# A change to a kernel

A Trainium2 kernel in Tile for eight cores. Each change is traced through the code before it is run; then its result is given, and at the end why.

## The inputs

From the reference program:

~~~python
kernel_name = 'mk_macaron_d1_jaxref_r8_ae27de'
~~~

The reference program's inputs, by name, type and shape, before any split over the cores:

~~~text
L0_attn_hidden_states: bfloat16 [4, 256, 512]
L0_attn_Wqkv: bfloat16 [512, 544]
L0_attn_Wo: bfloat16 [512, 512]
L0_ffn_router_w: bfloat16 [512, 16]
L0_ffn_router_b: bfloat16 [16]
L0_ffn_router_bias: bfloat16 [16]
L0_ffn_ew1: bfloat16 [16, 512, 128]
L0_ffn_eb1: bfloat16 [16, 128]
L0_ffn_ew2: bfloat16 [16, 512, 128]
L0_ffn_eb2: bfloat16 [16, 128]
L0_ffn_ew3: bfloat16 [16, 128, 512]
L0_ffn_eb3: bfloat16 [16, 512]
L0_ffn_sw1: bfloat16 [512, 256]
L0_ffn_sb1: bfloat16 [256]
L0_ffn_sw2: bfloat16 [512, 256]
L0_ffn_sb2: bfloat16 [256]
L0_ffn_sw3: bfloat16 [256, 512]
L0_ffn_sb3: bfloat16 [512]
~~~

## The kernel

This version passes the check below. Lines that stand in the diff are not repeated here, as marked.

~~~python
import numpy as np
import concourse.bass as bass
from concourse import mybir
from concourse.libnrt import PhysicalAddress, logical_to_physical_core_id
from concourse.kernels.custom_comms.operand import get_peer_info
BF = mybir.dt.bfloat16
F32 = mybir.dt.float32
I32 = mybir.dt.int32
ACT = mybir.ActivationFunctionType
# ... lines 10 to 51 stand in the diff
def kernel(tc, ins, outs):
# ... lines 53 to 80 stand in the diff
        nc.scalar.dma_start(out=rbias[:], in_=i["router_bias"].unsqueeze(0).to_broadcast([128, 16]))
        brow = cst.tile([36, 128], BF, name="brow")
        nc.scalar.dma_start(out=brow[0:16, :], in_=i["eb1"][:])
# ... lines 84 to 89 stand in the diff
        nc.sync.dma_start(out=sw2[:], in_=i["sw2"].rearrange("(p c) n -> p c n", c=4))
        sw3 = cst.tile([128, 2, 512], BF, name="sw3")
        nc.sync.dma_start(out=sw3[:], in_=i["sw3"].rearrange("(c p) n -> p c n", c=2))
        b3 = cst.tile([17, 512], BF, name="b3")
        nc.sync.dma_start(out=b3[0:16, :], in_=i["eb3"][:])
        nc.sync.dma_start(out=b3[16:17, :], in_=i["sb3"].unsqueeze(0))
# ... lines 96 to 111 stand in the diff
        def load_slot(s, e):
            d = bass.ds(e, 1)
            nc.sync.dma_start(out=s1[s][:].unsqueeze(1), in_=i["ew1"][d].rearrange("e (p c) n -> p e c n", c=4))
            nc.sync.dma_start(out=s2[s][:].unsqueeze(1), in_=i["ew2"][d].rearrange("e (p c) n -> p e c n", c=4))
            nc.sync.dma_start(out=s3[s][:].unsqueeze(1), in_=i["ew3"][d].rearrange("e p n -> p e n"))
        ones_r = cst.tile([1, 128], BF, name="ones_r")
# ... lines 118 to 123 stand in the diff
        nc.scalar.activation(warm[:], mhalf[0:1, :], ACT.Exp)
        wqe = cst.tile([128, 4, 8, 4, 32], BF, name="wqe")
        wke = cst.tile([128, 4, 4, 32], BF, name="wke")
        nc.vector.memset(wqe[:], 0.0)
        nc.vector.memset(wke[:], 0.0)
        def expand_weights():
# ... lines 130 to 142 stand in the diff
            bp = ps_a.tile([128, 36], BF, name="bp", tag="a")
# ... lines 144 to 150 stand in the diff
            nc.vector.bn_aggr(out=mv[:], in_=st[:])
            rstd = wk.tile([128, 1], F32, name="rstd")
            ve = wk.tile([128, 1], F32, name="ve")
            nc.vector.tensor_scalar(ve[:], mv[:, 1:2], 1e-5, None, ALU.add)
            nc.gpsimd.tensor_tensor(rstd[:], ve[:], mhalf[:], ALU.pow)
            xn = wk.tile([128, 512], BF, name="xn")
            nc.vector.tensor_scalar(xn[:], xt, mv[:, 0:1], rstd[:], ALU.subtract, ALU.mult)
            tp = ps_a.tile([128, 4, 128], BF, name="tp", tag="a")
# ... lines 159 to 177 stand in the diff
                hmm(hp, lambda c: sw1[:, c, 128 * sh:128 * sh + 128], lambda c: sw2[:, c, 128 * sh:128 * sh + 128])
                shp.append(hp)
            nmax = wk.tile([128, 1], F32, name="nmax")
            nc.vector.tensor_reduce(nmax[:], lg[:], AX.X, ALU.max, negate=True)
            ex = wk.tile([128, 16], F32, name="ex")
            sm = wk.tile([128, 1], F32, name="sm")
            nc.scalar.activation(ex[:], lg[:], ACT.Exp, bias=nmax[:], scale=1.0, accum_out=sm[:])
            rs = wk.tile([128, 1], F32, name="rs")
            nc.vector.reciprocal(rs[:], sm[:])
            sc = wk.tile([128, 16], F32, name="sc")
            nc.vector.scalar_tensor_tensor(sc[:], ex[:], rs[:], rbias[:], ALU.mult, ALU.add)
            gm = wk.tile([128, 8], F32, name="gm")
            nc.gpsimd.memset(gm[:, 4:8], -1e30)
            nc.vector.tensor_reduce(gm[:, 0:4], sc[:].rearrange("t (g e) -> t g e", g=4), AX.X, ALU.max)
            g8 = wk.tile([128, 8], F32, name="g8")
            nc.vector.max(g8[:], gm[:])
            pen = wk.tile([128, 4], F32, name="pen")
            nc.vector.tensor_scalar(pen[:], gm[:, 0:4], g8[:, 1:2], -1e30, ALU.is_lt, ALU.mult)
            ms = wk.tile([128, 16], F32, name="ms")
            nc.vector.tensor_tensor(
                ms[:].rearrange("t (g e) -> t g e", g=4),
                sc[:].rearrange("t (g e) -> t g e", g=4),
                pen[:].unsqueeze(2).to_broadcast([128, 4, 4]),
                ALU.add,
            )
            m8 = wk.tile([128, 8], F32, name="m8")
# ... lines 204 to 210 stand in the diff
            k8 = wk.tile([1, 8], F32, name="k8")
            nc.vector.max(k8[:], key[:])
            a8 = wk.tile([1, 8], F32, name="a8")
            nc.vector.tensor_scalar(a8[:], k8[:], 16.0, -16.0, ALU.is_ge, ALU.mult)
            ei = wk.tile([1, 12], I32, name="ei")
            nc.vector.tensor_tensor(ei[:, 0:6], a8[:, 0:6], k8[:, 0:6], ALU.add)
            nc.vector.tensor_copy(ei[:, 6:8], k8[:, 4:8:2])
            eng = [ENG.Activation, ENG.PE, ENG.DVE, ENG.SP, ENG.Pool]
            why = "values are built in 0..31 by the kernel from clamped counts"
            _, ev = nc.values_load_multi_w_load_instructions(ei[0:1, 0:8], engines=eng, min_val=0, max_val=31, skip_runtime_bounds_check_because=why)
            E = [nc.s_assert_within(v, 0, 15, skip_runtime_bounds_check_because=why) for v in ev[0:6]]
            if not resident:
                for s in range(6):
                    load_slot(s, E[s])
            gate = wk.tile([128, 17], BF, name="gate")
            nc.gpsimd.memset(gate[:, 16:17], 1.0)
            nc.vector.scalar_tensor_tensor(gate[:, 0:16], ms[:], m8[:, 1:2], sc[:], ALU.is_ge, ALU.mult)
            def act(hp, b1, b1h, b2, g, w3t, start):
                s = wk.tile([128, 128], F32, name="s", bufs=3)
                nc.scalar.activation(s[:], hp[:, 0:128], ACT.Tanh, bias=b1h, scale=0.5)
                u = wk.tile([128, 128], F32, name="u", bufs=3)
                h = wk.tile([128, 128], BF, name="h", bufs=3)
                if g is not None:
                    nc.vector.scalar_tensor_tensor(u[:], s[:], 1.0, g, ALU.add, ALU.mult)
                else:
                    nc.vector.tensor_scalar(u[:], s[:], 1.0, None, ALU.add)
                nc.vector.scalar_tensor_tensor(u[:], hp[:, 128:256], b2, u[:], ALU.add, ALU.mult)
                nc.vector.scalar_tensor_tensor(h[:], hp[:, 0:128], b1, u[:], ALU.add, ALU.mult)
                nc.tensor.matmul(y, h[:], w3t, start=start, stop=False)
            for sh in range(2):
                act(shp[sh], bT[:, 16 + sh:17 + sh], bTh[:, 16 + sh:17 + sh], bT[:, 34 + sh:35 + sh], None, sw3[:, sh, :], sh == 0)
            def expert(s, e):
                d = bass.ds(e, 1)
                hp = ps_a.tile([128, 384], F32, name="hp", tag="a")
                if resident:
                    hmm(hp, lambda c: w1[:, d, c, :].squeeze(1), lambda c: w2[:, d, c, :].squeeze(1))
                else:
                    hmm(hp, lambda c: s1[s][:, c, :], lambda c: s2[s][:, c, :])
                nc.tensor.matmul(hp[:, 256:384], gate[:, d].to_broadcast([128, 128]), ident, start=True, stop=True)
                act(hp, bT[:, d], bTh[:, d], bT[:, bass.ds(e + 18, 1)], hp[:, 256:384],
                    w3[:, d, :].squeeze(1) if resident else s3[s][:], False)
            for s in range(4):
                expert(s, E[s])
            with tc.If(ev[6] >= 16):
                kk = wk.tile([1, 16], F32, name="kk")
                nc.vector.match_replace(kk[:], k8[:], key[:], -1.0)
                k8b = wk.tile([1, 8], F32, name="k8b")
                nc.vector.max(k8b[:], kk[:])
                nc.vector.tensor_tensor(ei[:, 8:10], a8[:, 6:8], k8[:, 6:8], ALU.add)
                nc.vector.tensor_copy(ei[:, 10:11], k8b[:, 0:1])
                _, ev2 = nc.values_load_multi_w_load_instructions(ei[0:1, 8:11], engines=eng, min_val=0, max_val=31, skip_runtime_bounds_check_because=why)
                E2 = [nc.s_assert_within(v, 0, 15, skip_runtime_bounds_check_because=why) for v in ev2[0:2]]
                if not resident:
                    for s in range(2):
                        load_slot(6 + s, E2[s])
                for s in range(4, 6):
                    expert(s, E[s])
                with tc.If(ev[7] >= 16):
                    for s in range(2):
                        expert(6 + s, E2[s])
                    with tc.If(ev2[2] >= 16):
                        a8b = wk.tile([1, 8], F32, name="a8b")
                        nc.vector.tensor_scalar(a8b[:], k8b[:], 16.0, -16.0, ALU.is_ge, ALU.mult)
                        eib = wk.tile([1, 8], I32, name="eib")
                        nc.vector.tensor_tensor(eib[:], a8b[:], k8b[:], ALU.add)
                        with tc.For_i(0, 8, 1) as it:
                            _, (e,) = nc.values_load_multi_w_load_instructions(eib[0:1, bass.ds(it, 1)], engines=eng, min_val=0, max_val=15, skip_runtime_bounds_check_because=why)
# ... lines 278 to 384 stand in the diff
                if me != 0:
                    pa = PhysicalAddress.from_phys(logical_to_physical_core_id(base, arm.node_id_4), node_id=arm.node_id_4)
                    pi = get_peer_info(arm.pa, pa)
                    cc.remote_dma(every[:, me, :], yo[:], remote_sem=s_y, **_peer(pi))
                else:
                    n = 0
                    for m in range(1, 8):
# ... lines 392 to 398 stand in the diff
~~~

## The check

Each version is built for the chip and then run in the instruction-level simulator with its race detector on. The run must end, and the outputs must be finite and agree with the reference within bounds. A version can fail by a data race, a semaphore race, a deadlock, NaN or inf, wrong values, a read of memory that it has not written, or a refusal by the build. The simulator fills memory that was never written with NaN and refuses most reads of bytes that still belong to an earlier tile. Tile gives a tile its slot at its first write; tiles of one tag take their slots in the order in which the code first writes them, while other ready work may be reordered; a deadlock over slots is found when the kernel is built.

## Change 1, to the kernel above

~~~diff
--- before.py
+++ after.py
@@ -10,42 +10,58 @@
 ALU = mybir.AluOpType
 AX = mybir.AxisListType
 ENG = mybir.EngineType
-NEG = -30000.0
-RES = False
+NEG = -1.0e30
+BIG = 3.0e38
+QMAX = 3.3
+KMAX = 0.57
+OKMIN = 128
 def input_shard_spec():
-    return {"L0_attn_hidden_states": (("core_a", "core_b"), "hbm", None)}
+    return {"L0_attn_hidden_states": (("core_a", "core_b"), None, None)}
 def _bf(a):
     import ml_dtypes
     return np.asarray(a, dtype=np.float32).astype(ml_dtypes.bfloat16)
 def _consts():
     slopes = (2.0 ** -0.25) ** np.arange(1, 33, dtype=np.float64)
+    n = np.arange(128)
     qc = np.zeros((2, 8, 128), np.float32)
-    kown = np.zeros((2, 128), np.float32)
-    ksend = np.zeros((2, 2, 128), np.float32)
+    kc = np.zeros((2, 2, 128), np.float32)
     for g in range(4):
         b = 32 * g
         for c in range(8):
-            s = np.float32(slopes[g * 8 + c])
+            s = np.float32(slopes[c * 4 + g])
             hi = np.float32(_bf(s)); mid = np.float32(_bf(s - hi)); lo = np.float32(_bf(s - hi - mid))
             qc[0, c, b + 16], qc[0, c, b + 17], qc[0, c, b + 18] = hi, mid, lo
             qc[1, c, b + 19] = -hi
-            qc[0, c, b + 20] = 1.0
-        kown[0, b + 16:b + 19] = 1.0
-        kown[1, b + 19] = 1.0
-        for par in range(2):
-            ksend[par, 0, b + 16:b + 19] = 1.0
-            ksend[par, 1, b + 16:b + 19] = -128.0
-            ksend[par, 1, b + 19] = 1.0
-            ksend[par, 1, b + 20] = NEG if par == 1 else 0.0
-    rows = np.stack([np.arange(128), np.ones(128)]).astype(np.float32)
-    qrows = np.stack([np.ones(128), np.arange(128)]).astype(np.float32)
-    small = np.concatenate([qc.reshape(2, 1024), kown, rows, qrows], axis=1)
+        for r in range(2):
+            kc[r, 0, b + 16:b + 19] = 1.0
+            kc[r, 1, b + 16:b + 19] = r
+            kc[r, 1, b + 19] = 1.0
+    krows = np.stack([2 * n, np.ones(128)]).astype(np.float32)
+    small = np.zeros((8, 896), np.float32)
+    for c4 in range(4):
+        for q in range(2):
+            small[2 * c4 + q, 0:128] = qc[q, c4]
+            small[2 * c4 + q, 128:256] = qc[q, 4 + c4]
+            small[2 * c4 + q, 256 + 128 * c4:384 + 128 * c4] = (np.ones(128), n + np.where(n < 64, 63, 127))[q]
+    small[0:2, 768:896] = krows
     ident = np.eye(128, dtype=np.float32)
-    j = np.arange(128)
-    mask = np.where(j[:, None] <= j[None, :], 0.0, NEG).astype(np.float32)
-    big = np.concatenate([ident, mask], axis=1)
-    iota16 = np.tile(np.arange(16, dtype=np.float32)[None], (1, 1))
-    return _bf(small), _bf(ksend.reshape(4, 128)), _bf(big), iota16
+    clip = np.zeros((2, 128, 2, 64), np.float32)
+    add = np.full((2, 128, 4, 64), NEG, np.float32)
+    j = np.arange(64)
+    for r in range(2):
+        own = j[:, None] <= j[None, :]
+        oth = (j[:, None] <= j[None, :]) if r == 1 else (j[:, None] < j[None, :])
+        clip[r, :, 0] = np.concatenate([own, oth]) * BIG
+        clip[r, :, 1] = np.concatenate([oth, own]) * BIG
+        for col, (first, isown) in enumerate(((0, 1), (0, 0), (64, 0), (64, 1))):
+            kp = 2 * (first + j) + (r if isown else 1 - r)
+            add[r, :, col, :] = np.where(kp[None, :] <= 2 * n[:, None] + r, 0.0, NEG)
+    iota16 = np.arange(16, dtype=np.float32)[None]
+    lim = np.full((128, 4), 1000.0, np.float32)
+    lim[n % 32 < 16] = [QMAX, -QMAX, KMAX, -KMAX]
+    lim[:, 1::2] = -lim[:, 0::2]
+    return (_bf(small), _bf(kc.reshape(4, 128)), _bf(ident), _bf(clip.reshape(256, 128)),
+            _bf(add.reshape(256, 256)), iota16, lim)
 def _peer(pi):
     pid, rid, mask = (getattr(pi, f) for f in ("peer_pid", "peer_routing_id", "peer_dma_mask"))
     return dict(pid=pid, routing_id=rid, dma_engine_mask=mask)
@@ -53,28 +69,25 @@
     nc = tc.nc
     i = {k.replace("L0_ffn_", "").replace("L0_attn_", ""): v[:] for k, v in ins.items()}
     out = outs[0][:]
-    small_np, ksend_np, big_np, iota_np = _consts()
-    small_d = nc.inline_tensor(small_np, name="c_small")
-    ksend_d = nc.inline_tensor(ksend_np, name="c_ksend")
-    big_d = nc.inline_tensor(big_np, name="c_big")
-    iota_d = nc.inline_tensor(iota_np, name="c_iota")
+    small_d, kc_d, ident_d, clip_d, add_d, iota_d, lim_d = (
+        nc.inline_tensor(a, name=f"c_{n}") for n, a in zip(("small", "kc", "ident", "clip", "add", "iota", "lim"), _consts()))
     pid_sp = nc.sync.partition_id()
     from contextlib import ExitStack
     with ExitStack() as es:
         P = lambda name, bufs=1, **k: es.enter_context(tc.tile_pool(name=name, bufs=bufs, **k))
         cst = P("cst")
         wk = P("wk", 2)
-        ps_a = P("ps_a", 3, space=bass.MemoryType.PSUM)
+        ps_a = P("ps_a", 5, space=bass.MemoryType.PSUM)
+        ps_w = P("ps_w", 1, space=bass.MemoryType.PSUM)
         ps_y = P("ps_y", 1, space=bass.MemoryType.PSUM)
-        ps_s = P("ps_s", 2, space=bass.MemoryType.PSUM)
         x_in = cst.tile([128, 512], BF, name="x_in")
-        nc.sync.dma_start(out=x_in[:], in_=i["hidden_states"][0])
-        big = cst.tile([128, 256], BF, name="big")
-        nc.scalar.dma_start(out=big[:], in_=big_d[:])
-        ident = big[:, 0:128]
-        maskt = big[:, 128:256]
+        par = pid_sp % 2
+        nc.sync.dma_start(out=x_in[:].unsqueeze(1), in_=i["hidden_states"][0].rearrange("(i r) n -> i r n", r=2)[:, bass.ds(par, 1), :])
+        ident_t = cst.tile([128, 128], BF, name="ident_t")
+        nc.scalar.dma_start(out=ident_t[:], in_=ident_d[:])
+        ident = ident_t[:]
         rw = cst.tile([128, 4, 16], BF, name="rw")
-        nc.sync.dma_start(out=rw[:], in_=i["router_w"].rearrange("(p c) e -> p c e", c=4))
+        nc.scalar.dma_start(out=rw[:], in_=i["router_w"].rearrange("(p c) e -> p c e", c=4))
         rb = cst.tile([1, 16], BF, name="rb")
         nc.scalar.dma_start(out=rb[:], in_=i["router_b"].unsqueeze(0))
         rbias = cst.tile([128, 16], BF, name="rbias")
@@ -84,6 +97,8 @@
         nc.scalar.dma_start(out=brow[16:18, :], in_=i["sb1"].rearrange("(e n) -> e n", n=128))
         nc.scalar.dma_start(out=brow[18:34, :], in_=i["eb2"][:])
         nc.scalar.dma_start(out=brow[34:36, :], in_=i["sb2"].rearrange("(e n) -> e n", n=128))
+        lim = cst.tile([128, 4], F32, name="lim")
+        nc.scalar.dma_start(out=lim[:], in_=lim_d[:])
         sw1 = cst.tile([128, 4, 256], BF, name="sw1")
         nc.sync.dma_start(out=sw1[:], in_=i["sw1"].rearrange("(p c) n -> p c n", c=4))
         sw2 = cst.tile([128, 4, 256], BF, name="sw2")
@@ -96,16 +111,24 @@
         wqkv = cst.tile([128, 4, 544], BF, name="wqkv")
         nc.sync.dma_start(out=wqkv[:], in_=i["Wqkv"].rearrange("(p c) n -> p c n", c=4))
         wo = cst.tile([128, 4, 512], BF, name="wo")
-        small = cst.tile([2, 1408], BF, name="small")
+        small = cst.tile([8, 896], BF, name="small")
         nc.sync.dma_start(out=small[:], in_=small_d[:])
-        ksend = cst.tile([2, 128], BF, name="ksend")
-        par = pid_sp % 2
-        nc.sync.dma_start(out=ksend[:], in_=ksend_d[bass.ds(par * 2, 2), :])
+        kc = cst.tile([2, 128], BF, name="kc")
+        nc.sync.dma_start(out=kc[:], in_=kc_d[bass.ds(par * 2, 2), :])
         iota = cst.tile([1, 16], F32, name="iota")
         nc.sync.dma_start(out=iota[:], in_=iota_d[:])
+        clip = cst.tile([128, 2, 64], BF, name="clip")
+        nc.sync.dma_start(out=clip[:].rearrange("p c q -> p (c q)"), in_=clip_d[bass.ds(par * 128, 128), :])
+        addm = cst.tile([128, 256], BF, name="addm")
         w1 = cst.tile([128, 16, 4, 128], BF, name="w1")
         w2 = cst.tile([128, 16, 4, 128], BF, name="w2")
         w3 = cst.tile([128, 16, 512], BF, name="w3")
+        def load_experts(a, b):
+            s = slice(a, b)
+            nc.sync.dma_start(out=w1[:, s], in_=i["ew1"][s].rearrange("e (p c) n -> p e c n", c=4))
+            nc.sync.dma_start(out=w2[:, s], in_=i["ew2"][s].rearrange("e (p c) n -> p e c n", c=4))
+            nc.sync.dma_start(out=w3[:, s], in_=i["ew3"][s].rearrange("e p n -> p e n"))
+        load_experts(0, 4)
         s1 = [cst.tile([128, 4, 128], BF, name=f"s1_{s}") for s in range(9)]
         s2 = [cst.tile([128, 4, 128], BF, name=f"s2_{s}") for s in range(9)]
         s3 = [cst.tile([128, 512], BF, name=f"s3_{s}") for s in range(9)]
@@ -118,6 +141,8 @@
         nc.vector.memset(ones_r[:], 1.0)
         ones = cst.tile([128, 128], BF, name="ones")
         nc.vector.memset(ones[:], 1.0)
+        zeros = cst.tile([128, 272], BF, name="zeros")
+        nc.gpsimd.memset(zeros[:], 0.0)
         mhalf = cst.tile([128, 1], F32, name="mhalf")
         nc.vector.memset(mhalf[:], -0.5)
         warm = cst.tile([1, 1], F32, name="warm")
@@ -130,13 +155,20 @@
             for k in range(4):
                 nc.gpsimd.tensor_copy(
                     wqe[:, k, :, :, 0:16],
-                    wqkv[:, k, 0:512].rearrange("p (g c d) -> p c g d", g=4, c=8),
+                    wqkv[:, k, 0:512].rearrange("p (c g d) -> p c g d", g=4, c=8),
                 )
             for g in range(4):
                 nc.gpsimd.tensor_scalar(wke[:, :, g, 0:16], wqkv[:, :, 512:528], 0.25, None, ALU.mult)
         every = cst.tile([128, 8, 512], BF, name="every")
-        kv_in = cst.tile([128, 144], BF, name="kv_in")
-        kv_out = cst.tile([128, 144], BF, name="kv_out")
+        kxu = cst.tile([128, 288], BF, name="kxu")
+        nc.gpsimd.memset(kxu[:], 0.0)
+        kx = cst.tile([128, 288], BF, name="kx")
+        kv_out = cst.tile([128, 160], BF, name="kv_out")
+        pb = [cst.tile([128, 8, 128], BF, name=f"pb{n}") for n in range(4)]
+        for t in pb:
+            nc.gpsimd.memset(t[:, :, 0:64], 0.0)
+        vo = cst.tile([128, 2, 17], BF, name="vo")
+        nc.gpsimd.memset(vo[:, :, 16:17], 1.0)
         bT = cst.tile([128, 36], F32, name="bT")
         bTh = cst.tile([128, 18], F32, name="bTh")
         def bias_columns():
@@ -144,7 +176,7 @@
             nc.tensor.transpose(bp[:], brow[:], ident[0:36, 0:36])
             nc.vector.tensor_copy(bT[:], bp[:])
             nc.vector.tensor_scalar(bTh[:], bp[:, 0:18], 0.5, None, ALU.mult)
-        def layernorm_T(xt, tag):
+        def layernorm_T(xt, wrap=False):
             st = wk.tile([128, 6], F32, name="st")
             nc.vector.bn_stats(out=st[:], in_=xt)
             mv = wk.tile([128, 2], F32, name="mv")
@@ -159,19 +191,21 @@
             v = xn[:].rearrange("t (p c) -> t c p", c=4)
             for c in range(4):
                 nc.tensor.transpose(tp[:, c, :], v[:, c, :], ident)
-            xT = wk.tile([128, 4, 128], BF, name="xT")
-            nc.vector.tensor_copy(xT[:, 0:2, :], tp[:, 0:2, :])
-            nc.scalar.copy(xT[:, 2:4, :], tp[:, 2:4, :])
+            xT = wk.tile([128, 4, 192], BF, name="xT")
+            nc.vector.tensor_copy(xT[:, 0:2, 0:128], tp[:, 0:2, :])
+            nc.scalar.copy(xT[:, 2:4, 0:128], tp[:, 2:4, :])
+            if wrap:
+                nc.vector.tensor_copy(xT[:, :, 128:192], tp[:, :, 0:64])
             return xT
         def ffn(xT, y, resident):
-            lg = ps_a.tile([128, 16], F32, name="lg", tag="a")
+            lg = ps_w.tile([128, 16], F32, name="lg", tag="w")
             nc.tensor.matmul(lg[:], ones_r[:], rb[:], start=True, stop=False)
             for c in range(4):
-                nc.tensor.matmul(lg[:], xT[:, c, :], rw[:, c, :], start=False, stop=(c == 3))
+                nc.tensor.matmul(lg[:], xT[:, c, 0:128], rw[:, c, :], start=False, stop=(c == 3))
             def hmm(hp, lhs1, lhs2):
                 for m, lhs in enumerate((lhs1, lhs2)):
                     for c in range(4):
-                        nc.tensor.matmul(hp[:, 128 * m:128 * m + 128], lhs(c), xT[:, c, :], start=(c == 0), stop=(c == 3))
+                        nc.tensor.matmul(hp[:, 128 * m:128 * m + 128], lhs(c), xT[:, c, 0:128], start=(c == 0), stop=(c == 3))
             shp = []
             for sh in range(2):
                 hp = ps_a.tile([128, 384], F32, name="hp", tag="a")
@@ -204,7 +238,7 @@
             nc.vector.max(m8[:], ms[:])
             msk = wk.tile([128, 16], BF, name="msk")
             nc.vector.tensor_scalar(msk[:], ms[:], m8[:, 1:2], 16.0, ALU.is_ge, ALU.mult)
-            cnt = ps_a.tile([128, 16], F32, name="cnt", tag="a")
+            cnt = ps_w.tile([128, 16], F32, name="cnt", tag="w")
             nc.tensor.matmul(cnt[:], ones[:], msk[:], start=True, stop=True)
             key = wk.tile([1, 16], F32, name="key")
             nc.vector.scalar_tensor_tensor(key[:], cnt[0:1, :], 16.0, iota[:], ALU.min, ALU.add)
@@ -278,107 +312,180 @@
                             if not resident:
                                 load_slot(8, e)
                             expert(8, e)
-            gtp = ps_a.tile([17, 128], BF, name="gtp", tag="a")
+            gtp = ps_w.tile([17, 128], BF, name="gtp", tag="w")
             nc.tensor.transpose(gtp[:], gate[:], ident)
             gT = wk.tile([17, 128], BF, name="gT")
             nc.vector.tensor_scalar(gT[:], gtp[:], 2.0, None, ALU.mult)
             nc.tensor.matmul(y, gT[:], b3[:], start=False, stop=True)
         groups = [list(range(8))]
-        with tc.collective(replica_groups=groups, shared_outs=[every[:], kv_in[:]], sems=2) as cc:
+        with tc.collective(replica_groups=groups, shared_outs=[every[:], kxu[:, 64:208]], sems=2) as cc:
             s_kv, s_y = cc.sems
-            xT0 = layernorm_T(x_in[:], "0")
+            xT0 = layernorm_T(x_in[:])
             bias_columns()
             expand_weights()
-            y0 = ps_y.tile([128, 512], F32, name="y0", tag="y")
-            ffn(xT0, y0[:], False)
+            y0 = ps_y.tile([128, 2, 512], F32, name="y0", tag="y")[:, 0, :]
+            ffn(xT0, y0, False)
             nc.sync.dma_start(out=wo[:], in_=i["Wo"].rearrange("(c p) n -> p c n", c=4))
-            for q in range(4 if RES else 0):
-                s = slice(4 * q, 4 * q + 4)
-                nc.sync.dma_start(out=w1[:, s], in_=i["ew1"][s].rearrange("e (p c) n -> p e c n", c=4))
-                nc.sync.dma_start(out=w2[:, s], in_=i["ew2"][s].rearrange("e (p c) n -> p e c n", c=4))
-                nc.sync.dma_start(out=w3[:, s], in_=i["ew3"][s].rearrange("e p n -> p e n"))
+            load_experts(4, 10)
             x1 = cst.tile([128, 512], F32, name="x1")
-            nc.vector.scalar_tensor_tensor(x1[:], y0[:], 0.25, x_in[:], ALU.mult, ALU.add)
-            xT1 = layernorm_T(x1[:], "1")
-            qc = small[:, 0:1024].rearrange("k (c r) -> k c r", c=8)
-            kown = small[:, 1024:1152]
-            krows = small[:, 1152:1280]
-            qrows = small[:, 1280:1408]
-            kp = ps_a.tile([128, 3, 128], F32, name="kp", tag="a")
-            for v, kc in enumerate((ksend[:], kown)):
+            nc.vector.scalar_tensor_tensor(x1[:], y0, 0.25, x_in[:], ALU.mult, ALU.add)
+            krows = small[0:2, 768:896]
+            kp = ps_a.tile([128, 128], F32, name="kp", tag="a")
+            nc.tensor.matmul(kp[:], kc[:], krows, start=True, stop=False)
+            qps = []
+            for hf in range(2):
+                qp = ps_a.tile([128, 4, 128], F32, name="qp", tag="a")
+                nc.tensor.matmul(qp[:].rearrange("p c q -> p (c q)"), small[:, 128 * hf:128 * hf + 128], small[:, 256:768], start=True, stop=False)
+                qps.append(qp)
+            xT1 = layernorm_T(x1[:], True)
+            for c in range(4):
+                nc.tensor.matmul(kp[:], wke[:, c].rearrange("p g d -> p (g d)"), xT1[:, c, 0:128], start=False, stop=(c == 3))
+            vp = ps_a.tile([128, 2, 16], F32, name="vp", tag="a")
+            for v in (1, 0):
                 for c in range(4):
-                    nc.tensor.matmul(kp[:, v, :], wke[:, c].rearrange("p g d -> p (g d)"), xT1[:, c, :], start=(c == 0), stop=False)
-                nc.tensor.matmul(kp[:, v, :], kc, krows, start=False, stop=True)
-            for c in range(4):
-                nc.tensor.matmul(kp[:, 2, 0:16], xT1[:, c, :], wqkv[:, c, 528:544], start=(c == 0), stop=(c == 3))
-            nc.vector.tensor_copy(kv_out[:, 0:128], kp[:, 0, :])
-            nc.vector.tensor_copy(kv_out[:, 128:144], kp[:, 2, 0:16])
+                    nc.tensor.matmul(vp[:, v, :], xT1[:, c, 64 * v:64 * v + 128], wqkv[:, c, 528:544], start=(c == 0), stop=(c == 3))
+            nc.vector.tensor_copy(kv_out[:].rearrange("p (b x) -> p b x", x=80)[:, :, 0:64], kp[:].rearrange("p (b x) -> p b x", x=64))
+            nc.scalar.copy(kv_out[:, 64:80], vp[:, 1, :])
             for arm in tc.SwitchCoreId([ENG.Pool]):
                 me = arm.logical % 8
                 base = arm.logical - me
                 pa = PhysicalAddress.from_phys(logical_to_physical_core_id(base + (me ^ 1), arm.node_id_4), node_id=arm.node_id_4)
                 pi = get_peer_info(arm.pa, pa)
-                cc.remote_dma(kv_in[:], kv_out[:], remote_sem=s_kv, **_peer(pi))
-            cc.wait_inc(s_kv, 16, acquire=[kv_in[:]])
-            kxo = cst.tile([128, 128], BF, name="kxo")
-            nc.scalar.copy(kxo[:], kp[:, 1, :])
-            vo = cst.tile([128, 2, 17], BF, name="vo")
-            nc.vector.memset(vo[:, :, 16:17], 1.0)
-            nc.vector.tensor_copy(vo[:, 0, 0:16], kp[:, 2, 0:16])
-            nc.vector.tensor_copy(vo[:, 1, 0:16], kv_in[:, 128:144])
+                cc.remote_dma(kxu[:, 64:208], kv_out[:, 0:144], remote_sem=s_kv, **_peer(pi))
+            nc.vector.tensor_copy(kxu[:, 0:64], kv_out[:, 0:64])
+            nc.vector.tensor_copy(kxu[:, 208:272], kv_out[:, 80:144])
+            nc.vector.tensor_copy(vo[0:64, 0, 0:16], vp[0:64, 0, :])
+            nc.vector.tensor_copy(vo[64:128, 1, 0:16], vp[64:128, 0, :])
             qx = cst.tile([128, 8, 128], BF, name="qx")
+            qxu = cst.tile([128, 8, 128], BF, name="qxu")
             for hf in range(2):
-                qp = ps_a.tile([128, 4, 128], F32, name="qp", tag="a")
-                for cc4 in range(4):
-                    c8 = hf * 4 + cc4
+                for c4 in range(4):
                     for c in range(4):
-                        nc.tensor.matmul(qp[:, cc4, :], wqe[:, c, c8].rearrange("p g d -> p (g d)"), xT1[:, c, :], start=(c == 0), stop=False)
-                    nc.tensor.matmul(qp[:, cc4, :], qc[:, c8, :], qrows, start=False, stop=True)
-                if hf == 0:
-                    nc.vector.tensor_copy(qx[:, 0:4, :], qp[:])
-                else:
-                    nc.scalar.copy(qx[:, 4:8, :], qp[:])
-            av = ps_y.tile([128, 2, 512], F32, name="av", tag="av")
+                        nc.tensor.matmul(qps[hf][:, c4, :], wqe[:, c, 4 * hf + c4].rearrange("p g d -> p (g d)"), xT1[:, c, 0:128], start=False, stop=(c == 3 and c4 == 3))
+                nc.vector.tensor_scalar(qx[:, 4 * hf:4 * hf + 4, :], qps[hf][:], lim[:, 0:1], lim[:, 1:2], ALU.min, ALU.max)
+                nc.scalar.copy(qxu[:, 4 * hf:4 * hf + 4, :], qps[hf][:])
+            cc.wait_inc(s_kv, 16, acquire=[kxu[:, 64:208]])
+            nc.vector.tensor_scalar(kx[:, 0:272], kxu[:, 0:272], lim[:, 2:3], lim[:, 3:4], ALU.min, ALU.max)
+            nc.vector.tensor_copy(vo[64:128, 0, 0:16], kxu[64:128, 128:144])
+            nc.vector.tensor_copy(vo[0:64, 1, 0:16], kxu[0:64, 128:144])
+            gatek = cst.tile([1, 8], BF, name="gatek")
+            nc.sync.dma_start(out=gatek[:], in_=kxu[0:1, 64:72])
+            load_experts(10, 16)
+            nc.sync.dma_start(out=addm[:], in_=add_d[bass.ds(par * 128, 128), :])
+            ka = kx[:, 0:128]
+            kb = kx[:, 144:272]
+            av = ps_y.tile([128, 2, 512], F32, name="av", tag="y")
             for hf in range(2):
+                nc.tensor.matmul(av[:, hf, 0:272], ident, zeros[:], start=True, stop=False)
+            pa_t = [cst.tile([128, 4, 128], BF, name=f"pa{n}") for n in range(8)]
+            rc = cst.tile([128, 2, 16], F32, name="rc")
+            an = cst.tile([128, 2, 16, 16], BF, name="an")
+            anf = an[:].rearrange("t b h d -> t (b h d)")
+            aT = cst.tile([128, 4, 128], BF, name="aT")
+            def scores_a(hf):
+                sa = []
                 for g in range(4):
                     r = slice(32 * g, 32 * g + 32)
-                    p_t = []
-                    for ch, kt in enumerate((kxo, kv_in)):
-                        sp = ps_s.tile([128, 512], F32, name="sp", tag="s")
-                        if ch == 0:
-                            nc.tensor.matmul(sp[:], ident, maskt.unsqueeze(1).to_broadcast([128, 4, 128]), start=True, stop=False)
-                        nc.tensor.matmul(sp[:], kt[r, 0:128], qx[r, 4 * hf:4 * hf + 4, :].rearrange("p c t -> p (c t)"), start=(ch == 1), stop=True)
-                        pt = wk.tile([128, 4, 128], BF, name="pt", bufs=4)
-                        nc.scalar.activation(pt[:].rearrange("p c t -> p (c t)"), sp[:], ACT.Exp)
-                        p_t.append(pt)
-                    for k in range(4):
-                        h = g * 8 + hf * 4 + k
-                        o = av[:, h // 16, (h % 16) * 17:(h % 16) * 17 + 17]
-                        for ch in range(2):
-                            nc.tensor.matmul(o, p_t[ch][:, k, :], vo[:, ch, :], start=(ch == 0), stop=(ch == 1))
-            rc = wk.tile([128, 2, 16], F32, name="rc")
-            an = wk.tile([128, 2, 16, 16], BF, name="an")
-            for b in range(2):
-                vv = av[:, b, 0:272].rearrange("t (h d) -> t h d", d=17)
-                nc.vector.reciprocal(rc[:, b, :], vv[:, :, 16])
-                nc.vector.tensor_tensor(an[:, b], vv[:, :, 0:16], rc[:, b, :].unsqueeze(2).to_broadcast([128, 16, 16]), ALU.mult)
-            atp = ps_a.tile([128, 4, 128], BF, name="atp", tag="a")
-            anf = an[:].rearrange("t b h d -> t (b h d)")
-            for c in range(4):
-                nc.tensor.transpose(atp[:, c, :], anf[:, 128 * c:128 * c + 128], ident)
-            aT = wk.tile([128, 4, 128], BF, name="aT")
-            nc.vector.tensor_copy(aT[:, 0:2, :], atp[:, 0:2, :])
-            nc.scalar.copy(aT[:, 2:4, :], atp[:, 2:4, :])
-            wop = ps_a.tile([128, 512], F32, name="wop", tag="a")
-            for c in range(4):
-                nc.tensor.matmul(wop[:], aT[:, c, :], wo[:, c, :], start=(c == 0), stop=(c == 3))
+                    sp = ps_a.tile([128, 4, 128], F32, name="sp", tag="a")
+                    nc.tensor.matmul(sp[:], ka[r], qx[r, 4 * hf:4 * hf + 4, :], start=True, stop=True)
+                    sa.append(sp)
+                for g in range(4):
+                    p = pa_t[4 * hf + g]
+                    nc.scalar.activation(p[:], sa[g][:], ACT.Exp)
+                    nc.vector.tensor_tensor(p[:, :, 0:64], p[:, :, 0:64], clip[:, 0:1, :].to_broadcast([128, 4, 64]), ALU.min)
+            def scores_b():
+                sb = []
+                for g in range(4):
+                    r = slice(32 * g, 32 * g + 32)
+                    sp = ps_a.tile([128, 8, 64], F32, name="sb", tag="a")
+                    nc.tensor.matmul(sp[:], kb[r], qx[r, :, 64:128], start=True, stop=True)
+                    sb.append(sp)
+                for g in range(4):
+                    v = pb[g][:, :, 64:128]
+                    nc.scalar.activation(v, sb[g][:], ACT.Exp)
+                    nc.vector.tensor_tensor(v, v, clip[:, 1:2, :].to_broadcast([128, 8, 64]), ALU.min)
+            def pv(hf):
+                for ch in range(2):
+                    for g in range(4):
+                        for c4 in range(4):
+                            hl = c4 * 4 + g
+                            p = pa_t[4 * hf + g][:, c4, :] if ch == 0 else pb[g][:, 4 * hf + c4, :]
+                            nc.tensor.matmul(av[:, hf, 17 * hl:17 * hl + 17], p, vo[:, ch, :], start=False, stop=(ch == 1 and g == 3 and c4 == 3))
+            def norm(hf):
+                vv = av[:, hf, 0:272].rearrange("t (h d) -> t h d", d=17)
+                nc.vector.reciprocal(rc[:, hf, :], vv[:, :, 16])
+                nc.vector.tensor_tensor(an[:, hf], vv[:, :, 0:16], rc[:, hf, :].unsqueeze(2).to_broadcast([128, 16, 16]), ALU.mult)
+            def out_proj(hf, wop):
+                atp = ps_a.tile([128, 2, 128], BF, name="atp", tag="a")
+                for c in range(2):
+                    nc.tensor.transpose(atp[:, c, :], anf[:, 128 * (2 * hf + c):128 * (2 * hf + c) + 128], ident)
+                nc.vector.tensor_copy(aT[:, 2 * hf:2 * hf + 2, :], atp[:])
+                for c in (2 * hf, 2 * hf + 1):
+                    nc.tensor.matmul(wop, aT[:, c, :], wo[:, c, :], start=(c == 0), stop=(c == 3))
+            scores_a(0)
+            scores_b()
+            scores_a(1)
+            pv(0)
+            norm(0)
+            wop = ps_w.tile([128, 512], F32, name="wop", tag="w")
+            out_proj(0, wop[:])
+            pv(1)
+            norm(1)
+            qkm = wk.tile([128, 2], F32, name="qkm")
+            nc.vector.tensor_reduce(qkm[:, 0:1], qxu[:], AX.XY, ALU.max, apply_absolute_value=True)
+            nc.vector.tensor_reduce(qkm[:, 1:2], kxu[:].rearrange("p (b x) -> p b x", x=144)[:, :, 0:128], AX.XY, ALU.max, apply_absolute_value=True)
+            ok1 = wk.tile([128, 32], F32, name="ok1")
+            rcf = rc[:].rearrange("t b h -> t (b h)")
+            nc.vector.tensor_scalar(ok1[:], rcf, 1e-30, None, ALU.is_ge)
+            ok2 = wk.tile([128, 34], BF, name="ok2")
+            nc.vector.tensor_tensor(ok2[:, 32:34], qkm[:], lim[:, 0:4:2], ALU.is_le)
+            nc.vector.scalar_tensor_tensor(ok2[:, 0:32], rcf, 1e30, ok1[:], ALU.is_le, ALU.mult)
+            okp = ps_a.tile([128, 34], F32, name="okp", tag="a")
+            nc.tensor.matmul(okp[:], ones[:], ok2[:], start=True, stop=True)
+            out_proj(1, wop[:])
+            oki = wk.tile([1, 1], F32, name="oki")
+            nc.vector.tensor_reduce(oki[:], okp[0:1, :], AX.X, ALU.min)
+            okn = wk.tile([1, 1], I32, name="okn")
+            nc.vector.tensor_copy(okn[:], oki[:])
+            _, (okv,) = nc.values_load_multi_w_load_instructions(
+                okn[0:1, 0:1], engines=[ENG.PE, ENG.Activation, ENG.DVE, ENG.Pool, ENG.SP], min_val=0, max_val=128,
+                skip_runtime_bounds_check_because="a count of 128 rows")
+            with tc.If(okv < OKMIN):
+                with tc.For_i(0, 8, 1) as it:
+                    qf = wk.tile([128, 128], BF, name="qf")
+                    nc.vector.tensor_copy(qf[:], qxu[:, bass.ds(it, 1), :].squeeze(1))
+                    for g in range(4):
+                        r = slice(32 * g, 32 * g + 32)
+                        fs = ps_a.tile([128, 256], F32, name="fs", tag="a")
+                        lq = qf[r, :]
+                        nc.tensor.matmul(fs[:, 0:128], lq, kxu[r, 0:128], start=True, stop=True)
+                        nc.tensor.matmul(fs[:, 128:256], lq, kxu[r, 144:272], start=True, stop=True)
+                        fm = wk.tile([128, 256], F32, name="fm")
+                        nc.vector.tensor_tensor(fm[:], fs[:], addm[:], ALU.add)
+                        mx = wk.tile([128, 1], F32, name="mx")
+                        nc.vector.tensor_reduce(mx[:], fm[:], AX.X, ALU.max, negate=True)
+                        fp = wk.tile([128, 256], BF, name="fp")
+                        nc.scalar.activation(fp[:], fm[:], ACT.Exp, bias=mx[:], scale=1.0)
+                        ft = ps_a.tile([128, 2, 128], BF, name="ft", tag="a")
+                        for n in range(2):
+                            nc.tensor.transpose(ft[:, n, :], fp[:, 128 * n:128 * n + 128], ident)
+                        fpt = wk.tile([128, 2, 128], BF, name="fpt")
+                        nc.vector.tensor_copy(fpt[:], ft[:])
+                        fo = ps_a.tile([128, 17], F32, name="fo", tag="a")
+                        for n in range(2):
+                            nc.tensor.matmul(fo[:], fpt[:, n, :], vo[:, n, :], start=(n == 0), stop=(n == 1))
+                        fr = wk.tile([128, 1], F32, name="fr")
+                        nc.vector.reciprocal(fr[:], fo[:, 16:17])
+                        nc.vector.tensor_scalar(anf[:, bass.ds(it * 64 + 16 * g, 16)], fo[:, 0:16], fr[:], None, ALU.mult)
+                out_proj(0, wop[:])
+                out_proj(1, wop[:])
             x2 = cst.tile([128, 512], F32, name="x2")
             nc.vector.tensor_tensor(x2[:], wop[:], x1[:], ALU.add)
-            xT2 = layernorm_T(x2[:], "2")
-            y2 = ps_y.tile([128, 512], F32, name="y2", tag="y")
-            ffn(xT2, y2[:], RES)
+            xT2 = layernorm_T(x2[:])
+            y2 = ps_y.tile([128, 2, 512], F32, name="y2", tag="y")[:, 0, :]
+            ffn(xT2, y2, True)
             yo = cst.tile([128, 512], BF, name="yo")
-            nc.vector.scalar_tensor_tensor(yo[:], y2[:], 0.25, x2[:], ALU.mult, ALU.add)
+            nc.vector.scalar_tensor_tensor(yo[:], y2, 0.25, x2[:], ALU.mult, ALU.add)
             for arm in tc.SwitchCoreId([ENG.Pool]):
                 me = arm.logical % 8
                 base = arm.logical - me
@@ -392,7 +499,8 @@
                         p2 = PhysicalAddress.from_phys(logical_to_physical_core_id(base + m, arm.node_id_4), node_id=arm.node_id_4)
                         n += bin(_peer(get_peer_info(p2, arm.pa))["dma_engine_mask"]).count("1")
                     cc.wait_inc(s_y, n, acquire=[every[:]])
-            of = out.rearrange("b (h p) n -> p (b h) n", p=128)
+            of = out.rearrange("b (i r) n -> i b r n", r=2)
             with tc.If(pid_sp == 0):
-                nc.sync.dma_start(out=of[:, 0, :], in_=yo[:])
-                nc.sync.dma_start(out=of[:, 1:8, :], in_=every[:, 1:8, :])
+                nc.sync.dma_start(out=of[:, 0, 0, :], in_=yo[:])
+                nc.sync.dma_start(out=of[:, 0, 1, :], in_=every[:, 1, :])
+                nc.sync.dma_start(out=of[:, 1:4], in_=every[:, 2:8, :].rearrange("p (b r) n -> p b r n", r=2))
~~~

### Trace

1. Hunks in order.
- Constants: `NEG`, `BIG`, `QMAX`, `KMAX`, `OKMIN` set; token split becomes even/odd (parity r); the shard spec drops "hbm"; new arrays small [8,896], kc, clip, add, lim.
- Setup: `ps_a` 3→5, new `ps_w` (1), `ps_y` tiles [128,2,512] F32, `ps_s` gone; `x_in` loads rows 2i+par.
- Tiles: `lim`, `kc`, `clip`, `addm`, `load_experts`, `zeros`, `kxu`, `kx`, `kv_out` [128,160], `pb`, `vo`.
- `layernorm_T` gains a wrap to 192 columns; `lg`, `cnt`, `gtp` move to tag "w".
- Attention is rewritten with clamped q/k, clip by min, a guard count and a fallback under `tc.If(okv < OKMIN)`; the second ffn is resident.
- Output rearranged to (i r).

2. PSUM space. `ps_a` 5 banks, `ps_w` 1, and `ps_y` one slot of 2×512×4 = 4096 bytes, 2 banks. The total is 8, exactly the bank count. SBUF stays far below: w1–w3 48 KiB, s1–s3 27 KiB, pa and pb 16 KiB, wqe 8, every 8, the rest small.

3. Slots of tag "a": can they deadlock? First writes after ffn 0 are kp, qp0, qp1, then `tp` of LayerNorm 1, then vp: five live at most, in five slots. The next is sa[0], which needs one released slot. `tp` frees after its three copies, kp after the `kv_out` copy, and qp0/qp1 after `tensor_scalar` and `scalar.copy`; none of those needs a score. Then four `sp`, four `sb`, four `sp`, each freed by its own Exp. No cycle.

4. Tag "w", one slot: lg is read by nmax and Exp before `cnt` is written; cnt is read by `key` before gtp. `wop` is held from `out_proj(0, ...)` to x2, and no other "w" tile is first written between. Tag "y": y0 is last read by x1, av by `norm(1)`, and the fallback does not touch av. Order holds.

5. Accumulation bits. qp: one `start=True` matmul covers all 512 columns, then sixteen with `start=False` add. The Trainium skill (PSUM page) says a matmul without first_mm adds where the bit is set, so each adds to the constant. av: `ident` times `zeros` over 0:272 starts each bank, and pv then adds with hl 0..15, columns 0..271. vp: v=1 finishes, then v=0 with start clears bits but not data, so vp[:,1] survives. Each bank's fill precedes its readers in the code, and Tile serializes ACT against DVE there.

6. Row tiles. `ka[r]` with r = 0, 32, 64, 96 writes a different `sp` per g; the fallback also takes a new `fs` per g. No two row tiles share a live tile.

7. Constants by hand. Row 2c4+q of small holds qc[q, c4] and qc[q, 4+c4], and its moving row is nonzero only in block c4, so `qp[:, c4]` = qc[0,c] + qc[1,c]·(n+63 or n+127). kc gives 2n+r in rows 16–18 (at most 255, exact in bf16) and 1 in row 19. The score bias is s·kpos − hi·(n+off); bf16 rounding of row 19 is the same for all keys of a query and cancels in the softmax.

8. Does Exp overflow on masked keys? Block A, query n=0, kpos 127: 127−63=64, times 0.84 gives 54. q·k is at most 16·3.3·0.57 = 30, so 84, below 88. Block B, n=64, kpos 255: 255−191=64, the same. `ALU.min` with 0 then clears masked entries and BIG keeps the others. The diagonal at n=0 gives −63·0.84 = −53, around 1e-23, above zero; the guard `rcf` in 1e-30..1e30 admits it. Clamp rows 16+ are ±1000 and the largest there is about 254·0.84.

9. Key/value layout. `kv_out` viewed as two of 80 takes K at 0:64 and 80:144, with V rotated by 64 (`xT1[:, c, 64:192]`) at 64:80; columns 0:144 are all written and sent. At the receiver: kxu 64:128 peer K first half, 128:144 V, 144:208 peer K second half; own K fills 0:64 and 208:272. ka is own-first|peer-first, kb peer-second|own-second. V rotated: partitions 64:128 hold peer tokens 0..63, matching `vo[64:128, 0]`; 0:64 hold 64..127, matching `vo[0:64, 1]`. Rows vp[0:64] and vp[64:128] fill the rest. clip[0] is [own, oth], clip[1] [oth, own]; for r=0 the other core's key 2j+1 ≤ 2n needs j<n, as written. Consistent.

10. Could a peer's write land before the local `memset(kxu[:], 0.0)`? The memset is coded before `tc.collective`, whose `shared_outs` names kxu[:, 64:208]. How the ready signals are ordered after it is in the builder, not in these lines. Local copies to 0:64 and 208:272 do not meet 64:208; readers of that range come after `cc.wait_inc(s_kv, 16, acquire=...)`. The gatek DMA likewise. Columns 272:288 carry zeros, and every slice taken of kx ends by 272. This remains the least visible order.

11. Heads. `(c g d)` and slopes[c*4+g] make head 4c+g; pv's hf·16+c4·4+g agrees, so anf is in natural order for Wo. Fallback column it·64+16g agrees too, and addm's four column blocks follow ka then kb.

12. Guard: qkm ≤ lim[:, 0:4:2] compares |q|, |k| with columns 0 and 2; kxu viewed as 2×144 skips V. `ones` times ok2 counts to 128; the minimum goes to an int32 and is loaded on all five engines. If it fires, aT and wop are rewritten before x2 reads them, with start at c=0. Operands: no GpSimd instruction touches PSUM, and each DVE op has at most one PSUM tensor.

13. Resident path: does every expert arrive? Loads 0–4, 4–10, 10–16 cover 16; `w1[:, d, c, :]` as a register-indexed stationary operand resembles `gate[:, d]`. `RES` has no remaining use in the printed lines. wrap=False leaves xT 128:192 unwritten, and all ffn slices stop at 128.

14. Input and output: with "hbm" dropped each core should hold 256 tokens, and `(i r)` picks 128. Core m=2b+r, and `of[:, 1:4]` takes every 2:8 as (b r); core 1 goes to [0,1]. All eight covered.

15. Weighing: no fault followed to an end. The riskiest access is the remote write into kxu after a local memset, closed toward readers by `cc.wait_inc(s_kv, 16, acquire=[kxu[:, 64:208]])` and toward the memset only by `shared_outs`. Smaller doubts are builder acceptance of the XY absolute reduction and the shard spec. The forecast is that it will pass, with a race on kxu as the next candidate.

Verdict before the run: it passes the check (chance of passing: 77 in 100).

### Result

The version passed the check.

## Why change 1 passed

A near version produced NaN or inf:

~~~text
concourse.bass_interp.WorkerFailure: Worker process crashed during simulation: 5 (exit code 1), 6 (exit code 1)
Worker 5 raised bass_rust.NonfiniteError: dt.float32@sp_1200_set:[[512, 128], [1, 512]]_acted has 132 nonfinite elements, 0.201416015625%
(The other workers' errors are in this exception's `raised`, and on stderr.)
~~~

From that version to this one (the hunks that bear on the fault; 10 others are left out):

~~~diff
--- before.py
+++ after.py
@@ -13,4 +13,6 @@
 NEG = -1.0e30
 BIG = 3.0e38
+QMAX = 3.3
+KMAX = 0.57
 OKMIN = 128
 def input_shard_spec():
@@ -41,5 +43,5 @@
             small[2 * c4 + q, 0:128] = qc[q, c4]
             small[2 * c4 + q, 128:256] = qc[q, 4 + c4]
-            small[2 * c4 + q, 256 + 128 * c4:384 + 128 * c4] = (np.ones(128), 2 * n)[q]
+            small[2 * c4 + q, 256 + 128 * c4:384 + 128 * c4] = (np.ones(128), n + np.where(n < 64, 63, 127))[q]
     small[0:2, 768:896] = krows
     ident = np.eye(128, dtype=np.float32)
@@ -56,6 +58,9 @@
             add[r, :, col, :] = np.where(kp[None, :] <= 2 * n[:, None] + r, 0.0, NEG)
     iota16 = np.arange(16, dtype=np.float32)[None]
+    lim = np.full((128, 4), 1000.0, np.float32)
+    lim[n % 32 < 16] = [QMAX, -QMAX, KMAX, -KMAX]
+    lim[:, 1::2] = -lim[:, 0::2]
     return (_bf(small), _bf(kc.reshape(4, 128)), _bf(ident), _bf(clip.reshape(256, 128)),
-            _bf(add.reshape(256, 256)), iota16)
+            _bf(add.reshape(256, 256)), iota16, lim)
 def _peer(pi):
     pid, rid, mask = (getattr(pi, f) for f in ("peer_pid", "peer_routing_id", "peer_dma_mask"))
@@ -343,21 +352,23 @@
                 pa = PhysicalAddress.from_phys(logical_to_physical_core_id(base + (me ^ 1), arm.node_id_4), node_id=arm.node_id_4)
                 pi = get_peer_info(arm.pa, pa)
-                cc.remote_dma(kx[:, 64:208], kv_out[:, 0:144], remote_sem=s_kv, **_peer(pi))
-            nc.vector.tensor_copy(kx[:, 0:64], kv_out[:, 0:64])
-            nc.vector.tensor_copy(kx[:, 208:272], kv_out[:, 80:144])
+                cc.remote_dma(kxu[:, 64:208], kv_out[:, 0:144], remote_sem=s_kv, **_peer(pi))
+            nc.vector.tensor_copy(kxu[:, 0:64], kv_out[:, 0:64])
+            nc.vector.tensor_copy(kxu[:, 208:272], kv_out[:, 80:144])
             nc.vector.tensor_copy(vo[0:64, 0, 0:16], vp[0:64, 0, :])
             nc.vector.tensor_copy(vo[64:128, 1, 0:16], vp[64:128, 0, :])
             qx = cst.tile([128, 8, 128], BF, name="qx")
+            qxu = cst.tile([128, 8, 128], BF, name="qxu")
             for hf in range(2):
                 for c4 in range(4):
                     for c in range(4):
                         nc.tensor.matmul(qps[hf][:, c4, :], wqe[:, c, 4 * hf + c4].rearrange("p g d -> p (g d)"), xT1[:, c, 0:128], start=False, stop=(c == 3 and c4 == 3))
-                nc.scalar.copy(qx[:, 4 * hf:4 * hf + 2, :], qps[hf][:, 0:2, :])
-                nc.vector.tensor_copy(qx[:, 4 * hf + 2:4 * hf + 4, :], qps[hf][:, 2:4, :])
-            cc.wait_inc(s_kv, 16, acquire=[kx[:, 64:208]])
-            nc.vector.tensor_copy(vo[64:128, 0, 0:16], kx[64:128, 128:144])
-            nc.vector.tensor_copy(vo[0:64, 1, 0:16], kx[0:64, 128:144])
+                nc.vector.tensor_scalar(qx[:, 4 * hf:4 * hf + 4, :], qps[hf][:], lim[:, 0:1], lim[:, 1:2], ALU.min, ALU.max)
+                nc.scalar.copy(qxu[:, 4 * hf:4 * hf + 4, :], qps[hf][:])
+            cc.wait_inc(s_kv, 16, acquire=[kxu[:, 64:208]])
+            nc.vector.tensor_scalar(kx[:, 0:272], kxu[:, 0:272], lim[:, 2:3], lim[:, 3:4], ALU.min, ALU.max)
+            nc.vector.tensor_copy(vo[64:128, 0, 0:16], kxu[64:128, 128:144])
+            nc.vector.tensor_copy(vo[0:64, 1, 0:16], kxu[0:64, 128:144])
             gatek = cst.tile([1, 8], BF, name="gatek")
-            nc.sync.dma_start(out=gatek[:], in_=kx[0:1, 64:72])
+            nc.sync.dma_start(out=gatek[:], in_=kxu[0:1, 64:72])
             load_experts(10, 16)
             nc.sync.dma_start(out=addm[:], in_=add_d[bass.ds(par * 128, 128), :])
~~~

The weakest place is the Exp over keys that are masked only afterwards. `scores_a` calls `ACT.Exp` before `ALU.min` with `clip`, so masked scores must already stay below fp32 overflow, about 88.7.

The near version's query offset was `2 * n`. In block A at n = 0, key 127, slope 0.841 gives about 107, which overflows. With q·k near 0, overflow needs key − 2n ≥ 106: 22 keys at n = 0, then 20, down to 2 at n = 10, 132 in all. The message counts 132 nonfinite elements in `sp_1200_set`. That this tile is the g = 0 one is likely, not printed.

Now `n + np.where(n < 64, 63, 127)` leaves at most 127 − 63 = 64 in block A and 255 − 191 = 64 in block B, about 54. The min/max with `lim` bounds q·k by 16·3.3·0.57, about 30, so about 84. One clamped or underflowing row, found through `qkm` or `rcf`, sends all rows of the core to the fallback, which uses `qxu`, `kxu` and a row maximum; whether this run entered it is not shown.

The rule is arithmetic from the code; the message shows the simulator refuses nonfinite values even where a later min would remove them.

On a chip. No chip run of this version is shown, and a pass in the simulator leaves that open.

The trace in hindsight. Step 8 decided it: it recomputed 64·0.84 plus 30 for both blocks. One false number there: "the largest there is about 254·0.84", that is about 213; `kx` rows 16 to 18 reach 2n+r = 255. Both are below 1000, so the clamp leaves them alone.

Step 8 also takes only q·k near 0 at the diagonal; at −30 the sum is near 1e-36, and `rcf` above 1e30 sends it to the fallback. Step 15 names the `kxu` remote write as riskiest, not the Exp. Step 10 left the memset order to the builder, a left-out matter; the pass settles it, the XY reduction and the shard spec for the build and the simulator only.

To carry over. When masking moves from before Exp to a clip after it, bound the largest masked score by position, slope and q·k against fp32 overflow, and check that rows outside the bound reach a safe path.
